# A change to a kernel

A Trainium2 kernel in Tile for eight cores. Each change is traced through the code before it is run; then its result is given, and at the end why.

## The inputs

From the reference program:

~~~python
kernel_name = 'mk_flamingo_gated_d1_seqx_r4_7792cc'
~~~

The reference program's inputs, by name, type and shape, before any split over the cores:

~~~text
x: bfloat16 [16, 128, 1024]
ctx_4096: bfloat16 [16, 128, 1024]
g_xattn: bfloat16 [1]
g_ffn: bfloat16 [1]
L0_xattn_Wq: bfloat16 [1024, 1024]
L0_xattn_Wk: bfloat16 [1024, 256]
L0_xattn_Wv: bfloat16 [1024, 256]
L0_xattn_Wo: bfloat16 [1024, 1024]
L0_ffn_W_gate: bfloat16 [2752, 1024]
L0_ffn_W_up: bfloat16 [2752, 1024]
L0_ffn_W_down: bfloat16 [1024, 2752]
~~~

## The kernel

This version passes the check below.

~~~python
from contextlib import ExitStack
from concourse import bass, mybir
from concourse.libnrt import (
    PhysicalAddress,
    get_dma_mask_from_physical,
    logical_to_physical_core_id,
)
BF = mybir.dt.bfloat16
F32 = mybir.dt.float32
AF = mybir.ActivationFunctionType
ALU = mybir.AluOpType
AX = mybir.AxisListType
ET = mybir.EngineType
GROUPS = [list(range(8))]
ALL8 = ("core_a", "core_b", "hbm")
FS = 344
ROWS = [128, 128, 88]
ORDER = [(b, hq, p) for hq in range(2) for b in range(2) for p in range(2)]
N_ARMS = 512
ORDER_OF_WORK = """
pm0 pm1 A0 A2 R0 Q3a Q1a R2 Q3b Q1b Qc3a C0 A1 Qc1a B0 Q0a R1 m0 Q2a f06 X0 A3 f02 e0 B1 Q2b R3
Q0b m1 Qc2a C1 f04 Qc0a X1 f00 A6 f03 e1 B3 V0a R6 V0b m3 A5 f05 Vc0 C3 R5 X3 D1 e3 D0 r1 r0 B5
E1 A4 m5 C5 E0 X5 R4 B6 V1a m6 e5 V1b f13 B4 T00 m4 f07 Vc1 C4 A7 f01 t00a X4 f15 B2 D5 e4 R7
W000 m2 D4 r5 C2 E5 X2 r4 f14 B7 D3 e2 E4 W001 f11 T01 f16 m7 C6 C7 t01a f10 X6 X7 r3 D2 E3 e7
W002 r2 E2 W003 f12 e6 T10 x00 D7 W010 f17 D6 W011 t10v r6 r7 W012 E6 E7 W013 y00 T11 W110 x01
t11a W100 y01 W101 g0 W102 s0 W103 a0 W111 x10 W112 Y01 y10 Y00 z01a W113 z00v S5 S4 x11 G1 y11
G0 g1 s1 S4ca G2 a1 S5ca Y11 Y10 z11a G3 z10v
"""
EPS = 1e-5
LAST = [(0, 0, [512]), (0, 512, [512]), (1, 0, [256]), (1, 256, [256]), (1, 512, [256]), (1, 768, [128, 128])]
def input_shard_spec():
    return {
        "x": (ALL8, None, None),
        "ctx_4096": (ALL8, None, None),
        "L0_ffn_W_gate": (ALL8, None),
        "L0_ffn_W_up": (ALL8, None),
        "L0_ffn_W_down": (ALL8, None),
    }
def kernel(tc, ins, outs):
    nc = tc.nc
    x, ctx = ins["x"], ins["ctx_4096"]
    wq, wk, wv, wo = (ins["L0_xattn_W" + c] for c in "qkvo")
    wg, wu, wd = (ins["L0_ffn_W_" + c] for c in ("gate", "up", "down"))
    out = outs[0]
    with (
        tc.sbuf_pool(name="big", bufs=1) as big,
        tc.sbuf_pool(name="small", bufs=1) as small,
        tc.sbuf_pool(name="rot", bufs=2) as rot,
        ExitStack() as stack,
    ):
        body(tc, nc, stack, big, small, rot, x, ctx, wq, wk, wv, wo, wg, wu, wd,
             ins["g_xattn"], ins["g_ffn"], out)
def body(tc, nc, stack, big, small, rot, x, ctx, wq, wk, wv, wo, wg, wu, wd, g1, g2, out):
    pe, dve, act, pool, sp = nc.tensor, nc.vector, nc.scalar, nc.gpsimd, nc.sync
    def at(shape, off, name, dt=BF):
        return big.tile(shape, dt, name=name, offset=off)
    OW = [0, 32768, 65536]
    ctx_s = at([128, 2, 1024], 69632, "ctx_s")
    ctxT = at([128, 8, 256], 73728, "ctxT")
    xn = at([128, 2, 1024], 77824, "xn")
    xnT = at([128, 8, 256], 81920, "xnT")
    wk_s = at([128, 8, 256], 88064, "wk_s")
    wv_s = at([128, 8, 256], 92160, "wv_s")
    wq_r = at([128, 8, 1024], 49152, "wq_r")
    wq_s = at([128, 8, 2, 4, 4, 32], 96256, "wq_s")
    wo_s = at([128, 8, 1024], 112640, "wo_s")
    ngu = [at([128, 2, -(-n // 32), 256], 135168 + 4096 * i, f"ngu{i}") for i, n in enumerate(ROWS)]
    ndr = at([128, 8, 88], 150528, "ndr")
    sgu = [at([128, 16 * n], 151936 + 4096 * i, f"sgu{i}") for i, n in enumerate(ROWS)]
    sd = at([128, 22, 128], 163456, "sd")
    x_s = at([128, 2, 1024], 169088, "x_s")
    qT = at([128, 2, 2, 4, 128], 173184, "qT")
    kT = at([128, 2, 256], 177280, "kT")
    V = at([128, 2, 8, 34], 178304, "V")
    x1 = at([128, 2, 1024], 187648, "x1", F32)
    act.preload_act_table_set("natural_log_exp_and_others")
    gb = small.tile([128, 2], BF, name="gb")
    act.dma_start(out=gb[:, 0:1], in_=g1[None, :].to_broadcast([128, 1]))
    act.dma_start(out=gb[:, 1:2], in_=g2[None, :].to_broadcast([128, 1]))
    for b in range(2):
        sp.dma_start(out=x_s[:, b, :], in_=x[b])
    for b in range(2):
        sp.dma_start(out=ctx_s[:, b, :], in_=ctx[b])
    sp.dma_start(out=wk_s[:], in_=wk[:, :].rearrange("(k p) n -> p k n", p=128))
    wqv = wq[:, :].rearrange("(k p) n -> p k n", p=128)
    for i, ks in ((0, slice(0, 4)), (0, slice(4, 8)), (1, slice(0, 8))):
        sp.dma_start(out=wq_r[:, ks, i * 512:(i + 1) * 512], in_=wqv[:, ks, i * 512:(i + 1) * 512])
    sp.dma_start(out=wv_s[:], in_=wv[:, :].rearrange("(k p) n -> p k n", p=128))
    def blocks(i):
        if i < 2:
            return [(64 * c + 32 * i, 32 * c) for c in range(4)]
        return [(256, 0), (288, 32), (312, 56)]
    def load_share(i):
        for j, src in enumerate((wg, wu)):
            for c, (row, _) in enumerate(blocks(i)):
                sp.dma_start(out=ngu[i][:, j, c, :],
                             in_=src[row:row + 32, :].rearrange("f (q e) -> q f e", q=4))
    load_share(0)
    wdv = wd[:, :].rearrange("d (r f) -> d r f", f=FS)
    sp.dma_start(out=ndr[:], in_=wdv[:, :, 256:344])
    wov = wo[:, :].rearrange("(k p) n -> p k n", p=128)
    for ks in (slice(0, 4), slice(4, 8)):
        sp.dma_start(out=wo_s[:, ks, :], in_=wov[:, ks, :])
    load_share(1)
    load_share(2)
    ident = small.tile([128, 128], BF, name="ident")
    pool.memset(ident[:], 0.0)
    pool.affine_select(out=ident[:], in_=ident[:], compare_op=ALU.not_equal, fill=1.0,
                       base=0, pattern=[[-1, 128]], channel_multiplier=1)
    eps = small.tile([128, 1], F32, name="eps")
    dve.memset(eps[:], EPS)
    dve.memset(V[:, :, :, 32:33], 1.0)
    mbuf = [small.tile([128, 4, 32], BF, name=f"mbuf{u}") for u in range(8)]
    for u in range(8):
        (pool if u > 1 else dve).memset(mbuf[u][:], 0.0)
    N = {}
    def stats(src, b, i, tag):
        if ("st", tag, b) not in N:
            N["st", tag, b] = rot.tile([128, 2, 6], F32, name="st" + tag)
        dve.bn_stats(out=N["st", tag, b][:, i, :], in_=src[:, b, i * 512:(i + 1) * 512])
    def aggr(b, tag):
        mv = N["mv", tag, b] = rot.tile([128, 2], F32, name="mv" + tag)
        dve.bn_aggr(out=mv[:], in_=N["st", tag, b][:].rearrange("p a c -> p (a c)"))
    def rstd(b, tag):
        mv = N["mv", tag, b]
        rs = N["rs", tag, b] = rot.tile([128, 1], F32, name="rs" + tag)
        act.activation(out=rs[:], in_=mv[:, 1:2], func=AF.Ln, bias=eps[:])
        act.activation(out=rs[:], in_=rs[:], func=AF.Exp, scale=-0.5)
    def apply(src, dst, b, tag):
        dve.tensor_scalar(out=dst[:, b, :], in0=src[:, b, :], scalar1=N["mv", tag, b][:, 0:1],
                          scalar2=N["rs", tag, b][:], op0=ALU.subtract, op1=ALU.mult)
    def half_transposed(src, dst, b, c, copy):
        t = pt([128, 4, 128], BF)
        for k in range(4 * c, 4 * c + 4):
            cols = (src[:, b, :].rearrange("p (d k) -> p k d", k=8)[:, k, :] if src is x2n
                    else src[:, b, k * 128:(k + 1) * 128])
            pe.transpose(t[:, k % 4, :], cols, ident[:])
        copy(out=dst[:, 4 * c:4 * c + 4, b * 128:(b + 1) * 128], in_=t[:])
    def transposed(src, dst, b, copies=(dve.tensor_copy, act.copy)):
        for c, copy in enumerate(copies):
            half_transposed(src, dst, b, c, copy)
    attn = at([128, 2, 1024], 199936, "attn")
    attnT = at([128, 8, 256], 69632, "attnT")
    x2n = at([128, 2, 1024], 88064, "x2n")
    x2nT = at([128, 8, 256], 195840, "x2nT")
    tg = small.tile([128, 2], F32, name="tg")
    WGU = [at([128, 8, 2, 8, n], OW[i], f"WGU{i}") for i, n in enumerate(ROWS)]
    WD = [at([128, 8, 11, 128], (88064, 112640)[i], f"WD{i}") for i in range(2)]
    pp = stack.enter_context(tc.psum_pool(name="pp", bufs=3))
    pw = stack.enter_context(tc.psum_pool(name="pw", bufs=1))
    early = tc.psum_pool(name="early", bufs=4)
    pools = [early.__enter__()]
    def pt(shape, dt=F32):
        return pools[-1].tile(shape, dt, name="p")
    idle = small.tile([128, 512], BF, name="idle")
    dve.memset(idle[:], 0.0)
    def warm(n, t=None):
        t = t or pt([128, 512])
        for _ in range(n):
            pe.matmul(t[:], lhsT=idle[:, 0:128], rhs=idle[:], start=True, stop=True)
    with tc.manual_schedule(engines={ET.PE, ET.DVE, ET.Activation}):
        warm(8)
        sel = small.tile([128, 4, 128], BF, name="sel")
        sel1 = small.tile([128, 4], F32, name="sel1")
        dve.tensor_reduce(out=sel1[:], in_=ident[:].rearrange("p (h r) -> p r h", h=4)[:, 0:4, :],
                          axis=AX.X, op=ALU.add)
        dve.tensor_copy(out=sel[:], in_=sel1[:].unsqueeze(2).to_broadcast([128, 4, 128]))
        def k_proj(hq):
            t = pt([128, 256])
            for k in range(8):
                pe.matmul(t[:], lhsT=wk_s[:, k, hq * 128:(hq + 1) * 128], rhs=ctxT[:, k, :],
                          start=k == 0, stop=k == 7)
            act.copy(out=kT[:, hq, :], in_=t[:])
        def v_proj(b, hq):
            t = pt([128, 128])
            for k in range(8):
                pe.matmul(t[:], lhsT=ctxT[:, k, b * 128:(b + 1) * 128], rhs=wv_s[:, k, hq * 128:(hq + 1) * 128],
                          start=k == 0, stop=k == 7)
            act.copy(out=V[:, b, 4 * hq:4 * hq + 4, 0:32], in_=t[:].rearrange("p (h d) -> p h d", d=32))
        for b in range(2):
            stats(x_s, b, 0, "a")
            stats(x_s, b, 1, "a")
            if b:
                transposed(ctx_s, ctxT, 0)
            aggr(b, "a")
            rstd(b, "a")
        apply(x_s, xn, 0, "a")
        transposed(ctx_s, ctxT, 1)
        apply(x_s, xn, 1, "a")
        transposed(xn, xnT, 0)
        k_proj(0)
        transposed(xn, xnT, 1)
        k_proj(1)
        gf = small.tile([128, 2], F32, name="gf")
        dve.tensor_scalar(out=gf[:], in0=gb[:], scalar1=20.0, scalar2=-20.0, op0=ALU.min, op1=ALU.max)
        act.activation(out=gf[:], in_=gf[:], func=AF.Exp, scale=2.0)
        dve.tensor_scalar(out=gf[:], in0=gf[:], scalar1=1.0, scalar2=None, op0=ALU.add)
        dve.reciprocal(out=gf[:], in_=gf[:])
        dve.tensor_scalar(out=tg[:], in0=gf[:], scalar1=-2.0, scalar2=1.0, op0=ALU.mult, op1=ALU.add)
        def q_permute(hq, ks, gs=range(4)):
            src = wq_r[:, ks, hq * 512:(hq + 1) * 512].rearrange(
                "p k (h g d) -> p k h g d", h=4, g=4)
            for g in gs:
                (dve if g < 2 else pool).tensor_copy(
                    out=wq_s[:, ks, hq, g, :, :], in_=src[:, :, :, g, :])
        def q_proj(hq, g):
            t = pt([128, 256])
            for k in range(8):
                pe.matmul(t[:], lhsT=wq_s[:, k, hq, g, :, :].rearrange("p h d -> p (h d)"),
                          rhs=xnT[:, k, :], start=k == 0, stop=k == 7)
                if k == 3:
                    yield
            (act.copy if g % 2 or hq else dve.tensor_copy)(
                out=qT[:, hq, :, g, :], in_=t[:].rearrange("p (b q) -> p b q", b=2))
            yield
        def flip_gu(i, j, only=None):
            n = ROWS[i]
            rows = sgu[i][:, 0:16 * n].rearrange("p (j k f) -> p j k f", j=2, k=8)
            src = ngu[i][:, j].rearrange("p c (d k) -> p c k d", k=8)
            for c, (_, f) in enumerate(blocks(i)):
                if only in (None, c):
                    dve.transpose(out=rows[:, j, :, f:f + 32], in_=src[:, c, :, :])
        def load_d():
            view = wd[:, :].rearrange("(a c) (r f) -> a c r f", c=4, f=FS)
            for q in range(4):
                sp.dma_start(out=ndm[32 * q:32 * q + 32], in_=view[:, :, :, 64 * q:64 * q + 64])
        def flip_d(i, c):
            dve.transpose(out=sd[:, 8 * i:8 * i + 8, :].rearrange("p r (a c) -> p c r a", c=4)[:, c],
                          in_=ndm[:, c, :, 32 * i:32 * i + 32])
        def spread(qs):
            t = pt([128, 128 * len(qs)], BF)
            for n, q in enumerate(qs):
                c = (q - 16) * 128 if q < 21 else 576
                pe.transpose(t[:, n * 128:(n + 1) * 128],
                             ndr[:].rearrange("p r f -> p (r f)")[:, c:c + 128], ident[:])
            copy = (yield) or act.copy
            copy(out=sd[:, qs[0]:qs[-1] + 1, :], in_=t[:].rearrange("p (n c) -> p n c", c=128))
            yield
        def send_gu(*pieces):
            send([(WGU[i][:].rearrange("p r j k f -> p r (j k f)"), sgu[i][:, 0:16 * ROWS[i]])
                  for i in pieces])
        def send(pairs):
            views = [(d, s_) for d, s_ in pairs]
            with tc.collective(replica_groups=GROUPS, shared_outs=[d for d, _ in views],
                               sems=len(views)) as cc:
                incs = [cc.remote_dma_broadcast_einops(d, s_, remote_sem=cc.sems[n],
                                                       repeat="R p c -> S p R c")
                        for n, (d, s_) in enumerate(views)]
                for n, (d, _) in enumerate(views):
                    cc.wait_inc(cc.sems[n], incs[n], acquire=[d])
        def gate_up(t, lhs, cols):
            for gu in range(2):
                for k in range(8):
                    pe.matmul(t[:, gu, cols], lhsT=lhs(gu, k),
                              rhs=x2nT[:, k, cols], start=k == 0, stop=k == 7)
        def piece(i, q):
            return lambda gu, k: WGU[i][:, q, gu, k, :]
        ps_pool = tc.psum_pool(name="ps", bufs=2)
        if True:
            U = {}
            def parts(u):
                b, hq, p = ORDER[u]
                hs = [2 * p, 2 * p + 1]
                return b, hq, p, hs, [slice(32 * h, 32 * h + 32) for h in hs]
            def A(u):
                b, hq, p, hs, prs = parts(u)
                s = ps.tile([128, 2, 512], F32, name="s")
                for g in range(4):
                    for i, pr in enumerate(prs):
                        pe.matmul(s[:, i, g * 128:(g + 1) * 128], lhsT=qT[pr, hq, b, g, :],
                                  rhs=kT[pr, hq, b * 128:(b + 1) * 128],
                                  start=True, stop=True, tile_position=(pr.start, 0))
                U[u, "s"] = s
            def R(u):
                b, hq, p, hs, prs = parts(u)
                s = U[u, "s"]
                dve.tensor_reduce(out=mbuf[u][:, hs[0]:hs[0] + 2, 0:4],
                                  in_=s[:].rearrange("p h (g k) -> p h g k", g=4),
                                  axis=AX.X, op=ALU.max, negate=True)
            def B(u):
                mt = pt([128, 128], BF)
                pe.transpose(mt[:], mbuf[u][:].rearrange("p a c -> p (a c)"), ident[:])
                U[u, "mt"] = mt
            def m(u):
                mt = U[u, "mt"]
                mT = rot.tile([128, 128], BF, name="mT")
                act.copy(out=mT[:], in_=mt[:])
                U[u, "m"] = mT
            def C(u):
                b, hq, p, hs, prs = parts(u)
                st_ = U[u, "st"] = ps.tile([128, 2, 512], F32, name="s")
                for i, pr in enumerate(prs):
                    pe.matmul(st_[:, i, :], lhsT=kT[pr, hq, b * 128:(b + 1) * 128],
                              rhs=qT[pr, hq, b, :, :].rearrange("p g q -> p (g q)"),
                              start=True, stop=False, tile_position=(pr.start, 0))
            def X(u):
                b, hq, p, hs, prs = parts(u)
                mT, st_ = U[u, "m"], U[u, "st"]
                for g in range(4):
                    for i, pr in enumerate(prs):
                        pe.matmul(st_[:, i, g * 128:(g + 1) * 128], lhsT=sel[pr, g, :],
                                  rhs=mT[pr, :], start=False, stop=g == 3,
                                  tile_position=(pr.start, 0))
            def e(u):
                st_ = U[u, "st"]
                P = at([128, 2, 4, 128], 179392 + 2048 * (u % 4), f"P{u}")
                act.activation(out=P[:].rearrange("p h g q -> p h (g q)"), in_=st_[:],
                               func=AF.Exp, scale=32.0 ** -0.5)
                U[u, "P"] = P
            def O(u):
                if (u, "o") not in U:
                    U[u, "o"] = pt([128, 512])
                return U[u, "o"][:, 0:264].rearrange("p (e d) -> p e d", d=33)
            def D(u):
                b, hq, p, hs, prs = parts(u)
                P = U[u, "P"]
                o = O(u)
                for e in range(8):
                    pe.matmul(o[:, e, :], lhsT=P[:, e // 4, e % 4, :],
                              rhs=V[:, b, hq * 4 + hs[e // 4], 0:33], start=True, stop=True)
            def r(u):
                o = O(u)
                rc = U[u, "rc"] = rot.tile([128, 8], F32, name="rc")
                dve.reciprocal(out=rc[:], in_=o[:, :, 32])
            def E(u):
                b, hq, p, hs, prs = parts(u)
                o, rc = O(u), U[u, "rc"]
                c0 = hq * 512 + p * 256
                dve.tensor_tensor(
                    out=attn[:, b, c0:c0 + 256].rearrange("p (e d) -> p e d", d=32),
                    in0=o[:, :, 0:32], in1=rc[:].unsqueeze(2).to_broadcast([128, 8, 32]),
                    op=ALU.mult)
            def wo_tile(b, f):
                if b == f:
                    return pw.tile([128, 512], F32, name="w")[:]
                return ps.tile([128, 2, 512], F32, name="s")[:, 0, :]
            def W(b, f, n):
                if n == 0:
                    U[b, f, "w"] = wo_tile(b, f)
                for k in (2 * n, 2 * n + 1):
                    pe.matmul(U[b, f, "w"], lhsT=attnT[:, k, b * 128:(b + 1) * 128],
                              rhs=wo_s[:, k, f * 512:(f + 1) * 512], start=k == 0, stop=k == 7)
            def x(b, f):
                sl = slice(f * 512, (f + 1) * 512)
                dve.scalar_tensor_tensor(out=x1[:, b, sl], in0=U[b, f, "w"], scalar=tg[:, 0:1],
                                         in1=x_s[:, b, sl], op0=ALU.mult, op1=ALU.add)
            def V_(b, n):
                if n == 0:
                    U[b, "v"] = pt([128, 256])
                for k in range(4 * n, 4 * n + 4):
                    pe.matmul(U[b, "v"][:], lhsT=ctxT[:, k, b * 128:(b + 1) * 128], rhs=wv_s[:, k, :],
                              start=k == 0, stop=k == 7)
            def Vc(b):
                act.copy(out=V[:, b, :, 0:32], in_=U[b, "v"][:].rearrange("p (h d) -> p h d", d=32))
            def Q(g, n):
                if n == 0:
                    U[g, "q"] = pt([128, 256])
                for k in range(4 * n, 4 * n + 4):
                    pe.matmul(U[g, "q"][:], lhsT=wq_s[:, k, 1, g, :, :].rearrange("p h d -> p (h d)"),
                              rhs=xnT[:, k, :], start=k == 0, stop=k == 7)
            def Qc(g, copy):
                copy(out=qT[:, 1, :, g, :], in_=U[g, "q"][:].rearrange("p (b q) -> p b q", b=2))
            def T(src, dst, b, c):
                t = U[b, c, "t"] = pt([128, 4, 128], BF)
                for k in range(4 * c, 4 * c + 4):
                    cols = (src[:, b, :].rearrange("p (d k) -> p k d", k=8)[:, k, :] if src is x2n
                            else src[:, b, k * 128:(k + 1) * 128])
                    pe.transpose(t[:, k % 4, :], cols, ident[:])
            def tc_(dst, b, c, copy):
                copy(out=dst[:, 4 * c:4 * c + 4, b * 128:(b + 1) * 128], in_=U[b, c, "t"][:])
            def run(steps):
                for f in steps:
                    next(f)
            q0 = [q_proj(0, g) for g in range(4)]
            q_permute(0, slice(0, 4))
            run([q0[0], q0[1], q0[2]])
            q_permute(0, slice(4, 8))
            run([q0[0], q0[1], q0[2]])
            run([q0[3], q0[3]])
            early.__exit__(None, None, None)
            pools.append(pp)
            ps = ps_pool.__enter__()
            left = {0: 8, 1: 8}
            def flip(i, k):
                flip_gu(i, k // 4, k % 4)
                left[i] -= 1
                if not left[i]:
                    send_gu(i)
            S = {4: spread([16, 17, 18, 19]), 5: spread([20, 21])}
            first, pf = [], None
            engine = {"a": act.copy, "v": dve.tensor_copy}
            for op in ORDER_OF_WORK.split():
                c, arg = op[0], op[1:]
                if op in ("pm0", "pm1"):
                    q_permute(1, slice(0, 8), (0, 2, 3) if op == "pm0" else (1,))
                elif c in "ARBmCXeDrE":
                    {"A": A, "R": R, "B": B, "m": m, "C": C, "X": X, "e": e, "D": D, "r": r, "E": E}[c](int(arg))
                elif op[:2] == "Vc":
                    Vc(int(op[2]))
                elif c == "V":
                    V_(int(op[1]), "ab".index(op[2]))
                elif op[:2] == "Qc":
                    Qc(int(op[2]), engine[op[3]])
                elif c == "Q":
                    Q(int(op[1]), "ab".index(op[2]))
                elif c in "TY":
                    T(*((attn, attnT) if c == "T" else (x2n, x2nT)), int(op[1]), int(op[2]))
                elif c in "tz":
                    tc_(attnT if c == "t" else x2nT, int(op[1]), int(op[2]), engine[op[3]])
                elif c == "W":
                    W(*map(int, arg))
                elif c == "x":
                    x(*map(int, arg))
                elif c == "y":
                    stats(x1, int(op[1]), int(op[2]), "b")
                elif c == "g":
                    aggr(int(arg), "b")
                elif c == "s":
                    rstd(int(arg), "b")
                elif c == "a":
                    apply(x1, x2n, int(arg), "b")
                elif c == "f":
                    flip(*map(int, arg))
                elif c == "S":
                    if len(op) == 2:
                        next(S[int(op[1])])
                    else:
                        S[int(op[1])].send(engine[op[3]])
                elif c == "G":
                    if pf is None:
                        ps_pool.__exit__(None, None, None)
                        pf = stack.enter_context(tc.psum_pool(name="pf", bufs=4))
                    first.append(pf.tile([128, 2, 256], F32, name="f"))
                    gate_up(first[-1], piece(0, len(first) - 1), slice(0, 128))
        hT = at([128, 22, 256], 173184, "hT")
        pool.memset(hT[0:64, 21, :], 0.0)
        def swish(t, j):
            gs = rot.tile([128, 256], BF, name="gs", bufs=3)
            act.activation(out=gs[:], in_=t[:, 0, :], func=AF.Silu)
            dve.tensor_tensor(out=hT[:, j, :], in0=gs[:], in1=t[:, 1, :], op=ALU.mult)
        for q in range(4):
            gate_up(first[q], piece(0, q), slice(128, 256))
            swish(first[q], q)
            if q < 2:
                flip_gu(2, q)
        send_gu(2)
        WH = at([128, 8, 1408], 137216, "WH")
        def gather_rest(gu, ks):
            src = WGU[2][:, :, gu, ks, :].rearrange("p r k f -> p k r f")
            dve.tensor_copy(out=WH[:, ks, 640 * gu:640 * gu + 616].rearrange("p k (r f) -> p k r f", f=88),
                            in_=src[:, :, 0:7, :])
            dve.tensor_copy(out=WH[:, ks, 640 * gu + 616:640 * gu + 640], in_=src[:, :, 7, 0:24])
            dve.tensor_copy(out=WH[:, ks, 1280 + 64 * gu:1344 + 64 * gu], in_=src[:, :, 7, 24:88])
        ndm = at([128, 4, 8, 64], 151936, "ndm")
        load_d()
        for i in range(2):
            for q in range(0 if i else 4, 8):
                t = pf.tile([128, 2, 256], F32, name="f")
                gate_up(t, piece(i, q), slice(0, 256))
                swish(t, 8 * i + q)
                if i == 1 and q < 4:
                    flip_d(q // 2, 2 * q % 4)
                    flip_d(q // 2, 2 * q % 4 + 1)
                    if q == 3:
                        send([(WD[h][:].rearrange("p r j w -> p r (j w)"),
                               sd[:, 11 * h:11 * h + 11, :].rearrange("p j w -> p (j w)")) for h in range(2)])
                if i == 1 and 3 <= q < 7:
                    for gu in range(2):
                        gather_rest(gu, slice(2 * q - 6, 2 * q - 4))
        for q in range(5):
            t = pf.tile([128, 2, 256], F32, name="f")
            gate_up(t, lambda gu, k: WH[:, k, 640 * gu + 128 * q:640 * gu + 128 * q + 128], slice(0, 256))
            swish(t, 16 + q)
        t = pf.tile([128, 256], F32, name="f")
        for k in range(8):
            pe.matmul(t[:], lhsT=WH[:, k, 1280:1408], rhs=x2nT[:, k, :], start=k == 0, stop=k == 7)
        gs = rot.tile([128, 256], BF, name="gs", bufs=3)
        act.activation(out=gs[64:128, :], in_=t[0:64, :], func=AF.Silu)
        dve.tensor_tensor(out=hT[64:128, 21, :], in0=gs[64:128, :], in1=t[64:128, :], op=ALU.mult)
    outv = out[:, :, :].rearrange("(r b) p d -> b p r d", b=2)
    off, rv, ys = 0, [], []
    for n, (b, c0, widths) in enumerate(LAST):
        w = sum(widths)
        rv.append(at([128, 8, w], 16 * off, f"rv{n}"))
        ys.append(at([128, w], 169088 + 2 * off, f"y{n}"))
        off += w
    with tc.collective(replica_groups=GROUPS, shared_outs=[r[:] for r in rv],
                       sems=sum(len(ws) for _, _, ws in LAST)) as cc:
        sems = iter(cc.sems)
        for n, (b, c0, widths) in enumerate(LAST):
            lo, used = 0, []
            for w in widths:
                cols = slice(lo, lo + w)
                t = pt([128, w])
                c = c0 + lo
                for j in range(22):
                    pe.matmul(t[:], lhsT=hT[:, j, b * 128:(b + 1) * 128],
                              rhs=WD[j // 11][:, c // 128:(c + w) // 128, j % 11, :],
                              start=j == 0, stop=j == 21)
                dve.scalar_tensor_tensor(out=ys[n][:, cols], in0=t[:], scalar=tg[:, 1:2],
                                         in1=x1[:, b, c:c + w], op0=ALU.mult, op1=ALU.add)
                used.append(next(sems))
                lo += w
                store = outv[b][:, :, c0:c0 + lo] if lo == sum(widths) else None
                gather(tc, nc, cc, used, ys[n], rv[n], cols, store)
def lanes(arm, rank):
    base = arm.logical - arm.logical % 8
    src, to = (logical_to_physical_core_id(base + r, arm.node_id_4, trn_type="TRN2")
               for r in (rank, 0))
    return PhysicalAddress.from_phys(to), get_dma_mask_from_physical(src, to)
def gather(tc, nc, cc, sems, y, rv, cols, store):
    for arm in tc.SwitchCoreId([ET.Pool, ET.SP], n=N_ARMS):
        rank = arm.logical % 8
        if rank:
            pa, mask = lanes(arm, rank)
            cc.remote_dma(rv[:, rank, cols], y[:, cols], remote_sem=sems[-1], pid=pa.pnc,
                          routing_id=pa.rid, dma_engine_mask=mask)
        elif store is not None:
            cc.wait_entry_barrier(synchronizes=[rv[:]])
            nc.sync.dma_start(out=store[:, 0, :], in_=y[:])
            total = sum(lanes(arm, r)[1].bit_count() for r in range(1, 8))
            for sem in sems:
                cc.wait_inc(sem, total, acquire=[rv[:]])
            nc.sync.dma_start(out=store[:, 1:8, :], in_=rv[:, 1:8, :])
~~~

## The check

Each version is built for the chip and then run in the instruction-level simulator with its race detector on. The run must end, and the outputs must be finite and agree with the reference within bounds. A version can fail by a data race, a semaphore race, a deadlock, NaN or inf, wrong values, a read of memory that it has not written, or a refusal by the build. The simulator fills memory that was never written with NaN and refuses most reads of bytes that still belong to an earlier tile. Tile gives a tile its slot at its first write; tiles of one tag take their slots in the order in which the code first writes them, while other ready work may be reordered; a deadlock over slots is found when the kernel is built.

## Change 1, to the kernel above

~~~diff
--- before.py
+++ after.py
@@ -18,13 +18,13 @@
 ORDER = [(b, hq, p) for hq in range(2) for b in range(2) for p in range(2)]
 N_ARMS = 512
 ORDER_OF_WORK = """
-pm0 pm1 A0 A2 R0 Q3a Q1a R2 Q3b Q1b Qc3a C0 A1 Qc1a B0 Q0a R1 m0 Q2a f06 X0 A3 f02 e0 B1 Q2b R3
-Q0b m1 Qc2a C1 f04 Qc0a X1 f00 A6 f03 e1 B3 V0a R6 V0b m3 A5 f05 Vc0 C3 R5 X3 D1 e3 D0 r1 r0 B5
-E1 A4 m5 C5 E0 X5 R4 B6 V1a m6 e5 V1b f13 B4 T00 m4 f07 Vc1 C4 A7 f01 t00a X4 f15 B2 D5 e4 R7
-W000 m2 D4 r5 C2 E5 X2 r4 f14 B7 D3 e2 E4 W001 f11 T01 f16 m7 C6 C7 t01a f10 X6 X7 r3 D2 E3 e7
-W002 r2 E2 W003 f12 e6 T10 x00 D7 W010 f17 D6 W011 t10v r6 r7 W012 E6 E7 W013 y00 T11 W110 x01
-t11a W100 y01 W101 g0 W102 s0 W103 a0 W111 x10 W112 Y01 y10 Y00 z01a W113 z00v S5 S4 x11 G1 y11
-G0 g1 s1 S4ca G2 a1 S5ca Y11 Y10 z11a G3 z10v
+pm1 Q1a A0 A1 Q1b Q2a Q3a pm0 R1 Qc1a R0 A2 Q2b B0 Q3b C0 R2 m0 X0 A3 Qc2a B1 f05 Qc3a Q0a Q0b
+f04 R3 e0 C1 m1 X1 f02 Qc0a A5 B3 V0a B2 V0b f06 e1 A4 R5 C3 m3 X3 B5 m2 f01 Vc0 D0 D1 f03 R4 m5
+V1a C2 e3 A7 X2 V1b r0 r1 E0 B4 E1 T00 R7 e2 C5 A6 X5 m4 Vc1 B7 D2 f13 t00a D3 W000 f00 f07 e5
+C4 X4 R6 C7 m7 X7 B6 r2 r3 E2 D5 W001 E3 e4 D4 C6 f15 r5 f14 m6 X6 T10 e7 E5 r4 E4 T01 W010 D7
+f10 e6 f12 t01v W002 t10a D6 W003 W011 W012 W013 f16 r7 E7 f17 r6 E6 T11 W100 x00 W110 W101 y00
+x01 t11a W102 W103 W111 W112 y01 g0 f11 s0 a0 Y01 Y00 W113 S4 x10 y10 z01a S5 z00v G3 G1 G2 x11
+y11 g1 s1 S5ca a1 Y10 S4ca Y11 G0 z10a z11v
 """
 EPS = 1e-5
 LAST = [(0, 0, [512]), (0, 512, [512]), (1, 0, [256]), (1, 256, [256]), (1, 512, [256]), (1, 768, [128, 128])]
@@ -185,18 +185,18 @@
             aggr(b, "a")
             rstd(b, "a")
         apply(x_s, xn, 0, "a")
+        gf = small.tile([128, 2], F32, name="gf")
+        dve.tensor_scalar(out=gf[:], in0=gb[:], scalar1=20.0, scalar2=-20.0, op0=ALU.min, op1=ALU.max)
+        act.activation(out=gf[:], in_=gf[:], func=AF.Exp, scale=2.0)
         transposed(ctx_s, ctxT, 1)
         apply(x_s, xn, 1, "a")
         transposed(xn, xnT, 0)
+        dve.tensor_scalar(out=gf[:], in0=gf[:], scalar1=1.0, scalar2=None, op0=ALU.add)
+        dve.reciprocal(out=gf[:], in_=gf[:])
+        dve.tensor_scalar(out=tg[:], in0=gf[:], scalar1=-2.0, scalar2=1.0, op0=ALU.mult, op1=ALU.add)
         k_proj(0)
         transposed(xn, xnT, 1)
         k_proj(1)
-        gf = small.tile([128, 2], F32, name="gf")
-        dve.tensor_scalar(out=gf[:], in0=gb[:], scalar1=20.0, scalar2=-20.0, op0=ALU.min, op1=ALU.max)
-        act.activation(out=gf[:], in_=gf[:], func=AF.Exp, scale=2.0)
-        dve.tensor_scalar(out=gf[:], in0=gf[:], scalar1=1.0, scalar2=None, op0=ALU.add)
-        dve.reciprocal(out=gf[:], in_=gf[:])
-        dve.tensor_scalar(out=tg[:], in0=gf[:], scalar1=-2.0, scalar2=1.0, op0=ALU.mult, op1=ALU.add)
         def q_permute(hq, ks, gs=range(4)):
             src = wq_r[:, ks, hq * 512:(hq + 1) * 512].rearrange(
                 "p k (h g d) -> p k h g d", h=4, g=4)
~~~

### Trace

1. Hunk 1 replaces the whole `ORDER_OF_WORK` string. It reorders work on PE, DVE, ACT and Pool that touches `wq_s`, `qT`, `kT`, `mbuf`, `V`, `attn`, `attnT`, `x1`, `x2n`, `x2nT`, the flips into `sgu`, PSUM tags `p` (3 slots), `s` (2 slots of 2 banks), `w` and `f`, and the rotating tags `mT` and `rc`. Hunk 2 moves the `gf`/`tg` chain earlier, in two parts: DVE and ACT instructions on `gb`, `gf` and `tg`.

2. Start of the list, old: `pm0 pm1 A0 A2 R0 Q3a Q1a`. New: `pm1 Q1a A0 A1 Q1b Q2a Q3a pm0 R1 Qc1a`. The dispatcher maps these by `q_permute(1, slice(0, 8), (0, 2, 3) if op == "pm0" else (1,))`. So `pm1` writes `wq_s[:, 0:8, 1, 1]` alone, and `pm0` writes `wq_s[:, 0:8, 1, g]` for g = 0, 2 and 3. Groups 0 and 1 are written by DVE, groups 2 and 3 by Pool.

3. First trip, `Q1a`: its lhsT is `wq_s[:, k, 1, 1]`, k = 0..3. Writer: `pm1`, earlier in the text. `Q1b` reads k = 4..7, which `pm1` also covers. That use is served.

4. Next trip, `Q2a`: `Q(2, 0)` allocates a `p` tile and runs k = 0..3 with `lhsT=wq_s[:, k, 1, g, :, :]`, g = 2. Does anything earlier write `wq_s[:, 0:4, 1, 2]`? The earlier calls are `q_permute(0, slice(0, 4))` and `q_permute(0, slice(4, 8))`, both with hq = 0, and `pm1`, with g = 1. None covers hq = 1, g = 2.

5. Could another name have filled those bytes? `wq_s` starts at 96256 and holds 8·2·4·4·32·2 = 16384 bytes, up to 112640. One k takes 2048 bytes, hq = 1 adds 1024 and g = 2 adds 512, so k = 0 is read at 97792..98048. The neighbours are `wv_s`, ending at 96256, and `wo_s`, starting at 112640. `WD0` at 88064 + 22528 = 110592 does overlap, but it is filled only by the late send. No earlier writer exists under any name.

6. Could the scheduler move `pm0` ahead of `Q2a`? In program order the matmul is the reader and the copy a later write. Dependencies are tracked in that order, so the pair is write-after-read, and the copy waits for the matmul. PE is also inside `tc.manual_schedule`. Pool is not listed there, but its freedom to reorder does not turn a later write into a producer of an earlier read. `Q2a` therefore reads unwritten bytes.

7. `Q3a` comes before `pm0` as well and reads k = 0..3 of `wq_s[:, k, 1, 3]`, which only `pm0` writes. It has the same fault. `Q2b` and `Q3b` come after `pm0` and find k = 4..7 filled, but both accumulate onto the bad first halves. `Q0a` also follows `pm0`, and is served.

8. PSUM slots of tag `p`: `Q1a`, `Q2a`, `Q3a` fill three; `Qc1a` frees one; `B0` takes it; `m0` frees it; `Qc2a` frees another; then `B1` and, after `Qc3a`, `Q0a` fit. Middle trip: `mt3`, `v0`, `mt2` are live at `B2`; `m3` frees one before `B5`; `m2` and `Vc0` free two before `D0` and `D1`; `m5` frees one before `V1a`. `E0` comes before `B4` and `E1` before `T00`. The count stays at three at most, so no slot cycle appears in this stretch.

9. Slots of tag `s`: `A0`, `A1`, then `R1`, `R0`; `A2`, `C0`, `R2`; `A3`, `R3`, `e0`; `C1`, `A5`, `e1`; `A4`, `R5`; `C3`, `R4`; `C2`, `e3`; `A7`. At most two are live at every allocation here. The `mT` tile of m3 has been used by `X3` before m5 takes its turn.

10. `A5` needs all hq = 1 groups of `qT`: `Qc1a`, `Qc2a`, `Qc3a` and `Qc0a` all precede it. `D0` follows `Vc0`. The flips of piece 0 are f05, f04, f02, f06, f01, f03, f00, f07, eight in all, so `send_gu(0)` fires once at f07. Piece 1 gets f13, f15, f14, f10, f12, f16, f17, f11, also eight, with its send at f11. `WGU1` spans 32768..65536 and overlaps `wq_r` from 49152, but the permutes that read `wq_r` are all long past in the text.

11. Hunk 2: `gf` is first written from `gb`, loaded by two DMAs at the start. The Exp on ACT follows that DVE write. The add, reciprocal and final `tensor_scalar` follow in order, and `tg` is first read at `x00`. The operands are SBUF F32 with a BF input, on the same engines as before. The waits follow from tile accesses, and no reader moved ahead of its writer.

12. Weighing: the one fault found is certain on every schedule. At the seventh item or so of the list, `Q2a` loads weights from `wq_s[:, 0:4, 1, 2]`, which nobody has written; `Q3a` repeats it for group 3. The forecast is a read of never-written memory. NaN in `qT` would be its consequence further on, so that reading ranks second.

Verdict before the run: it reads memory that it has not written, or goes out of bounds (chance of passing: 2 in 100).

### Result

The version read memory that it had not written, or went out of bounds.

~~~text
concourse.bass_interp.WorkerFailure: Worker process crashed during simulation: 1 (exit code 1), 2 (exit code 1), 3 (exit code 1), 4 (exit code 1), 5 (exit code 1), 6 (exit code 1), 7 (exit code 1), 8 (exit code 1)
Worker 1 raised RuntimeError: Attempt to read data for sbuf tensor wq_s_110 (id: 13) accessed memory that's uninitialized
(The other workers' errors are in this exception's `raised`, and on stderr.)
~~~

## Trying a fix

Steps 4 to 7 found this fault. The tensor `wq_s_110` of the message is `wq_s`, read uninitialized by `Q2a` and likewise by `Q3a`; the id 13 and suffix 110 are only labels. Placing `pm0` before `Q2a` supplies groups 2 and 3 for both readers.

~~~diff
--- before.py
+++ after.py
@@ -19,5 +19,5 @@
 N_ARMS = 512
 ORDER_OF_WORK = """
-pm1 Q1a A0 A1 Q1b Q2a Q3a pm0 R1 Qc1a R0 A2 Q2b B0 Q3b C0 R2 m0 X0 A3 Qc2a B1 f05 Qc3a Q0a Q0b
+pm1 Q1a A0 A1 Q1b pm0 Q2a Q3a R1 Qc1a R0 A2 Q2b B0 Q3b C0 R2 m0 X0 A3 Qc2a B1 f05 Qc3a Q0a Q0b
 f04 R3 e0 C1 m1 X1 f02 Qc0a A5 B3 V0a B2 V0b f06 e1 A4 R5 C3 m3 X3 B5 m2 f01 Vc0 D0 D1 f03 R4 m5
 V1a C2 e3 A7 X2 V1b r0 r1 E0 B4 E1 T00 R7 e2 C5 A6 X5 m4 Vc1 B7 D2 f13 t00a D3 W000 f00 f07 e5
~~~

`pm0` now writes groups 0, 2 and 3 before `Q2a` and `Q3a`, while the orders within PE and DVE stay the same. Recounted to `z11v`, tag `p` never holds more than three tiles, `s` two, `mT` and `rc` two, and `x00` precedes `W110`. Every later reader follows its writer and both flip counts reach eight. A pass is likely; an uncounted race in the new order remains the risk. Chance of passing: 90 in 100.

The patched version passed the check.

The run confirms that the patch cures the fault: the reordered list, otherwise as the change had it, passes the check (not run on a chip). Nothing is undone. `Q2a` and `Q3a` now wait for the copies of their groups in `pm0`, which they need in any correct order. By the code, placing `pm0` directly after `pm1` would remove this fault as well (not run). The moved `gf` chain passed with the rest, and no run tested it alone.

## Why change 1 failed

The deciding rule here is that a matmul's read needs an earlier write of the same bytes, through the same tile, in program order. It comes from the code's order and the check's refusal of reads of unwritten memory. The base kernel was protected by `pm0 pm1` at the front.

By the code, a chip would be harmed too (not run): half of the k sum for groups 2 and 3 would use whatever those bytes held.

The trace in hindsight. The forecast before the first run was right. Step 4 decided it by listing the earlier `q_permute` calls and finding none for hq = 1, group 2. Step 6 closed the doubt that scheduling could move `pm0` ahead, and step 7 added `Q3a`.

Step 12 is loose, not wrong in substance, in "the seventh item or so": counting `pm1 Q1a A0 A1 Q1b Q2a`, `Q2a` is the sixth.

The failing version was built and reached the simulator, so its build already ruled out the deadlock over slots that steps 8 and 9 looked for. Its run could not settle the moved `gf` chain of step 11. The patched version keeps that chain and the rest of the new order, and passes, so no second fault showed behind the first in this check.

To carry over. When a work-order string is permuted and one token covers several groups, expand each token to the exact groups it writes. Then check that every consumer token of those groups stands later in the string.
